# A change to a kernel

A Trainium2 kernel in Tile for eight cores. Each change is traced through the code before it is run; then its result is given, and at the end why.

## The inputs

From the reference program:

~~~python
kernel_name = 'mk_flamingo_gated_d1_seqx_r8_91030b'
~~~

The reference program's inputs, by name, type and shape, before any split over the cores:

~~~text
x: bfloat16 [16, 256, 128]
ctx_512: bfloat16 [16, 1601, 64]
g_xattn: bfloat16 [1]
g_ffn: bfloat16 [1]
L0_xattn_Wk: bfloat16 [128, 128]
L0_xattn_bk: bfloat16 [128]
L0_xattn_Wq: bfloat16 [128, 128]
L0_xattn_bq: bfloat16 [128]
L0_xattn_Wv: bfloat16 [128, 128]
L0_xattn_bv: bfloat16 [128]
L0_xattn_Wck: bfloat16 [64, 128]
L0_xattn_bck: bfloat16 [128]
L0_xattn_Wcq: bfloat16 [128, 128]
L0_xattn_bcq: bfloat16 [128]
L0_xattn_Wcv: bfloat16 [64, 128]
L0_xattn_bcv: bfloat16 [128]
L0_xattn_Wp: bfloat16 [128, 128]
L0_xattn_bp: bfloat16 [128]
L0_ffn_rw1: bfloat16 [128, 512]
L0_ffn_rb1: bfloat16 [512]
L0_ffn_rw2: bfloat16 [512, 8]
L0_ffn_rb2: bfloat16 [8]
L0_ffn_w1: bfloat16 [8, 128, 512]
L0_ffn_b1: bfloat16 [8, 512]
L0_ffn_w2: bfloat16 [8, 512, 128]
L0_ffn_b2: bfloat16 [8, 128]
~~~

## The kernel

This version passes the check below. Parts that the changes do not touch are left out, as marked.

~~~python
import contextlib
from collections import deque
import concourse.bass as bass
import concourse.tile as tile
from concourse import mybir
BF = mybir.dt.bfloat16
F32 = mybir.dt.float32
I32 = mybir.dt.int32
ALU = mybir.AluOpType
ACT = mybir.ActivationFunctionType
AX = mybir.AxisListType
PSUM = bass.MemoryType.PSUM
MESH = ("core_a", "core_b", "hbm")
H, D, C, T = 16, 8, 128, 256
NB = 2
UB = 12
LAG = 2
SC = 1.0 / (8.0 ** 0.5)
SAFE = 70.0
def input_shard_spec():
    return {"x": (MESH, None, None), "ctx_512": (MESH, None, None)}
def kernel(tc, ins, outs):
    nc = tc.nc
    out = outs[0]
    V, S, G, PE, SP = nc.vector, nc.scalar, nc.gpsimd, nc.tensor, nc.sync
    with contextlib.ExitStack() as st:
        cp = st.enter_context(tc.tile_pool(name="const", bufs=1))
        wk = st.enter_context(tc.tile_pool(name="work", bufs=2))
        pp = st.enter_context(tc.tile_pool(name="probs", bufs=8))
        hp = st.enter_context(tc.tile_pool(name="hp", bufs=5))
        pa = st.enter_context(tc.tile_pool(name="pa", bufs=1, space=PSUM))
        banks = {nm: pa.tile([128, 512], F32, name=nm) for nm in ("acc", "bg")}
        slots = {"acc": (3, 144), "bg": (1, 512)}
        ps_stack = contextlib.ExitStack()
        ps = ps_stack.enter_context(tc.tile_pool(name="ps", bufs=2, space=PSUM))
        def sc_tile(name):
            return ps.tile([128, UB, 128], F32, name=name, tag="sc")
        def carve(bank, shape, dt, slot=0):
            w = slots[bank][1]
            lo = slot * w
# ... lines 41 to 51 left out
            return ap
        def bg_tile(shape, dt, name):
            return carve("bg", shape, dt)
        def acc_tile(shape, dt, slot):
            return carve("acc", shape, dt, slot)
        x_sb = cp.tile([128, 4, C], BF, name="x_sb")
        x_v = ins["x"][:].rearrange("b s c -> (b s) c").rearrange("(t p) c -> p t c", p=128)
        ctx = [cp.tile([128, 13, 64], BF, name=f"ctx{b}") for b in range(NB)]
        Wckv = cp.tile([128, 2, 256], BF, name="Wckv")
        def load_ctx(b, eng):
            eng.dma_start(out=ctx[b][:, 0:12, :], in_=ins["ctx_512"][b, 0:1536, :].rearrange("(p k) c -> p k c", k=12))
        def load_ctx_tail(b, eng):
            eng.dma_start(out=ctx[b][0:65, 12, :], in_=ins["ctx_512"][b, 1536:1601, :])
        def load_w(nm, eng, rows=128, cols=128):
            t = cp.tile([rows, cols], BF, name="w_" + nm)
            eng.dma_start(out=t[:], in_=ins[nm][:, :])
            return t
        def load_col(nm, eng):
            t = cp.tile([128, 1], BF, name="c_" + nm)
            eng.dma_start(out=t[:], in_=ins[nm][:].unsqueeze(1))
            return t
        SP.dma_start(out=x_sb[:, 0, :], in_=x_v[:, 0, :])
        load_ctx(0, SP)
        warm = cp.tile([128, 1], F32, name="warm")
# ... lines 76 to 97 left out
        g2 = cp.tile([128, 2], BF, name="g2")
        SP.dma_start(out=g2[:, 0:1], in_=ins["g_xattn"][:].unsqueeze(0).broadcast_to([128, 1]))
        SP.dma_start(out=g2[:, 1:2], in_=ins["g_ffn"][:].unsqueeze(0).broadcast_to([128, 1]))
        bp = cp.tile([1, 128], BF, name="bp")
        SP.dma_start(out=bp[:], in_=ins["L0_xattn_bp"][:].unsqueeze(0))
        rb2 = cp.tile([1, 8], BF, name="rb2")
        SP.dma_start(out=rb2[:], in_=ins["L0_ffn_rb2"][:].unsqueeze(0))
        b2 = cp.tile([8, 128], BF, name="b2")
        SP.dma_start(out=b2[:], in_=ins["L0_ffn_b2"][:, :])
        w1raw = cp.tile([128, 9, 512], BF, name="w1raw")
        w127 = cp.tile([128, 9, 512], BF, name="w127")
# ... lines 109 to 112 left out
        w2 = cp.tile([128, 8, 4, C], BF, name="w2")
        for e in range(8):
            SP.dma_start(out=w2[:, e], in_=ins["L0_ffn_w2"][e].rearrange("(k p) c -> p k c", p=128))
        rw2 = cp.tile([128, 4, 8], BF, name="rw2")
        SP.dma_start(out=rw2[:], in_=ins["L0_ffn_rw2"][:].rearrange("(k p) e -> p k e", p=128))
        hmask = cp.tile([128, H], F32, name="hmask")
        G.memset(hmask[:], 1.0)
        G.affine_select(out=hmask[:], in_=hmask[:], pattern=[[-8, H]], compare_op=ALU.is_ge, fill=0.0, base=0, channel_multiplier=1)
        G.affine_select(out=hmask[:], in_=hmask[:], pattern=[[8, H]], compare_op=ALU.is_ge, fill=0.0, base=7, channel_multiplier=-1)
        hm = cp.tile([128, H, 128], BF, name="hm")
        for h0 in range(0, H, 8):
            S.copy(out=hm[:, h0:h0 + 8, :], in_=hmask[:, h0:h0 + 8].unsqueeze(2).broadcast_to([128, 8, 128]))
        hmb = cp.tile([128, H], BF, name="hmb")
        ident = cp.tile([128, 128], BF, name="ident")
        V.memset(ident[:], 1.0)
        G.affine_select(out=ident[:], in_=ident[:], pattern=[[-1, 128]], compare_op=ALU.is_equal, fill=0.0, base=0, channel_multiplier=1)
        zer = cp.tile([128, 512], BF, name="zer")
        V.memset(zer[:], 0.0)
        ones1 = cp.tile([1, 128], BF, name="ones1")
        G.memset(ones1[:], 1.0)
        twos1 = cp.tile([1, 128], BF, name="twos1")
        G.memset(twos1[:], 2.0)
        v9c_all = cp.tile([128, NB * 12, H, 9], BF, name="v9c")
        v9c = [v9c_all[:, 12 * b:12 * b + 12] for b in range(NB)]
        v9s = cp.tile([128, 4, H, 9], BF, name="v9s")
        v9t = [cp.tile([128, 8, 2, 9], BF, name=f"v9t{b}") for b in range(NB)]
        v9l = [cp.tile([16, H, 9], BF, name=f"v9l{b}") for b in range(NB)]
# ... lines 140 to 147 left out
        yfix = cp.tile([128, 4 * H, 8], BF, name="yfix")
        G.memset(yfix[:], 0.0)
        fixm = cp.tile([128, C], I32, name="fixm")
        G.memset(fixm[:], 0)
        causal = cp.tile([128, 2, 256], F32, name="causal")
        G.memset(causal[:], 0.0)
        for u in range(2):
            G.affine_select(out=causal[:, u, :], in_=causal[:, u, :], pattern=[[-1, 256]], compare_op=ALU.is_ge, fill=-1e30, base=128 * u, channel_multiplier=1)
        def ln_parts(src, dst, n, tagp):
            mv = cp.tile([128, n, 2], F32, name=tagp + "mv")
            var = cp.tile([128, n], F32, name=tagp + "var")
            y = cp.tile([128, n], F32, name=tagp + "y")
            tmp = cp.tile([128, n], F32, name=tagp + "tmp")
            sts = cp.tile([128, n, 6], F32, name=tagp + "st")
            def stats():
                for t in range(n):
                    V.bn_stats(out=sts[:, t, :], in_=src(t))
                for t in range(n):
                    V.bn_aggr(out=mv[:, t, :], in_=sts[:, t, :])
            def guess():
                V.tensor_scalar(out=var[:], in0=mv[:, :, 1], scalar1=1e-5, scalar2=None, op0=ALU.add)
                V.tensor_scalar(out=y[:].bitcast(I32), in0=var[:].bitcast(I32), scalar1=1, scalar2=None, op0=ALU.logical_shift_right)
                V.tensor_scalar(out=y[:].bitcast(I32), in0=y[:].bitcast(I32), scalar1=-1, scalar2=0x5F3759DF, op0=ALU.mult, op1=ALU.add)
            def newton():
                V.tensor_mul(out=tmp[:], in0=y[:], in1=y[:])
                V.scalar_tensor_tensor(out=tmp[:], in0=tmp[:], scalar=-0.5, in1=var[:], op0=ALU.mult, op1=ALU.mult)
                V.scalar_tensor_tensor(out=y[:], in0=tmp[:], scalar=1.5, in1=y[:], op0=ALU.add, op1=ALU.mult)
            def norm():
                for t in range(n):
                    V.tensor_scalar(out=dst(t), in0=src(t), scalar1=mv[:, t, 0:1], scalar2=y[:, t:t + 1], op0=ALU.subtract, op1=ALU.mult)
            return [stats, lambda: [guess(), newton()], newton, norm]
        def layer_norm(src, dst, n, tagp):
            for f in ln_parts(src, dst, n, tagp):
                f()
        xn = cp.tile([128, 4, C], BF, name="xn")
        xT = cp.tile([128, 512], BF, name="xT")
        bias_f = {}
        def fcol(nm, col):
            t = cp.tile([128, 1], F32, name="f_" + nm)
            V.tensor_copy(out=t[:], in_=col[:])
            bias_f[nm] = t
        kT = cp.tile([128, 512], BF, name="kT")
        qT = cp.tile([128, 512], BF, name="qT")
        cqT = cp.tile([128, 512], BF, name="cqT")
        cqbd = [cp.tile([128, H, 128], BF, name=f"cqbd{t}") for t in range(4)]
        qbd = [cp.tile([128, H, 128], BF, name=f"qbd{t}") for t in range(4)]
        def transpose_x(t0, n):
            p = bg_tile([128, n * 128], BF, "ptx")
            for t in range(t0, t0 + n):
                PE.transpose(out=p[:, (t - t0) * 128:(t - t0 + 1) * 128], in_=xn[:, t, :], identity=ident[:])
            V.tensor_copy(out=xT[:, t0 * 128:(t0 + n) * 128], in_=p)
        def proj(W, bias, dst, lo, n):
            p = bg_tile([128, 512], F32, "pproj")
            PE.matmul(p[:, 0:n], W[:], xT[:, lo:lo + n], start=True, stop=True)
            V.tensor_scalar(out=dst[:, lo:lo + n], in0=p[:, 0:n], scalar1=bias_f[bias][:], scalar2=None, op0=ALU.add)
        def blockdiag(dst, src, t, h0, n):
            V.tensor_tensor(out=dst[t][:, h0:h0 + n, :], in0=src[:, t * 128:(t + 1) * 128].unsqueeze(1).broadcast_to([128, n, 128]), in1=hm[:, h0:h0 + n, :], op=ALU.mult)
        def vproj():
            p = bg_tile([128, 4, 128], F32, "pv")
            for t in range(4):
                PE.matmul(p[:, t, :], xT[:, t * 128:(t + 1) * 128], Wv[:], start=True, stop=True)
            V.tensor_copy(out=v9s[:, :, :, 0:8], in_=p.rearrange("p t (h d) -> p t h d", d=8))
        cT_all = cp.tile([128, NB, 7 * 128], BF, name="cT")
        cT = [cT_all[:, b, :].rearrange("p (m f) -> p m f", f=128) for b in range(NB)]
        ckT_all = cp.tile([128, NB, 1601], BF, name="ckT")
        ckT = [ckT_all[:, b, :] for b in range(NB)]
        klbd = [cp.tile([128, H], BF, name=f"klbd{b}") for b in range(NB)]
        Pm = [cp.tile([16, 256], BF, name=f"Pm{b}") for b in range(NB)]
        def copy(eng, out, in_):
            if eng is S:
                S.copy(out=out, in_=in_)
            else:
                eng.tensor_copy(out=out, in_=in_)
        def ctx_tr(b, pt, eng):
            for m in range(6):
                PE.transpose(out=pt[:, m, :], in_=ctx[b][:, 2 * m:2 * m + 2, :].rearrange("p k c -> p (k c)"), identity=ident[:])
            if b:
                PE.transpose(out=pt[0:64, 6, 0:65], in_=ctx[b][0:65, 12, :], identity=ident[0:65, 0:65])
            copy(eng, cT[b][:, 0:6, :], pt[:, 0:6, :])
            if b:
                copy(eng, cT[b][0:64, 6, 0:65], pt[0:64, 6, 0:65])
        def ctx_k(b, lo, hi, p, eng):
            a = lo
            while a < hi:
                hf, m = divmod(a, 6)
                w = min(4, hi - a, 6 - m)
                PE.matmul(p[:, (a - lo) * 128:(a - lo + w) * 128], Wckv[:, hf, 0:128], cT[b][:, m:m + w, :], start=True, stop=True)
                a += w
            o = ckT[b][:, lo * 128:hi * 128]
            if eng is S:
                S.activation(out=o, in_=p[:, 0:(hi - lo) * 128], func=ACT.Identity, bias=bias_f["bck"][:])
            else:
                V.tensor_scalar(out=o, in0=p[:, 0:(hi - lo) * 128], scalar1=bias_f["bck"][:], scalar2=None, op0=ALU.add)
        def ctx_v(b, j0):
            p = bg_tile([128, 4, 128], F32, "pcv")
            for j in range(j0, j0 + 4):
                hf, m = divmod(j, 6)
                PE.matmul(p[:, j - j0, :], cT[b][:, m, :], Wckv[:, hf, 128:256], start=True, stop=True)
            V.tensor_copy(out=v9c[b][:, j0:j0 + 4, :, 0:8], in_=p.rearrange("p j (h d) -> p j h d", d=8))
        def ctx_tr_tail(b):
            pt = bg_tile([128, 128], BF, "ptt")
            PE.transpose(out=pt[0:64, 0:65], in_=ctx[b][0:65, 12, :], identity=ident[0:65, 0:65])
            V.tensor_copy(out=cT[b][0:64, 6, 0:65], in_=pt[0:64, 0:65])
        cls = [cp.tile([64, 16], BF, name=f"cl{b}") for b in range(NB)]
        def ctx_last(b):
            V.tensor_copy(out=cls[b][:], in_=cT[b][0:64, 6, 64:65].broadcast_to([64, 16]))
        def ctx_tail(b):
# ... lines 255 to 265 left out
            klf = wk.tile([128, 1], F32, name="klf", tag="klf")
            V.tensor_copy(out=klf[:], in_=ckT[b][:, 1600:1601])
            V.tensor_scalar(out=klbd[b][:], in0=hmask[:], scalar1=klf[:], scalar2=None, op0=ALU.mult)
        def mini(b):
            p = bg_tile([16, 256], F32, "pmini")
            PE.matmul(p[:], klbd[b][:], cqT[:, b * T:(b + 1) * T], start=True, stop=True)
            S.activation(out=Pm[b][:], in_=p[:], func=ACT.Exp, scale=SC)
        cksq = [cp.tile([128, 1601], BF, name=f"cksq{b}") for b in range(NB)]
        sq = cp.tile([128, 3, 512], BF, name="sq")
        mxs = cp.tile([128, 8, H], BF, name="mxs")
        safe = cp.tile([1, 1], I32, name="safe")
        def square_ctx(b):
            V.tensor_mul(out=cksq[b][:], in0=ckT[b], in1=ckT[b])
        def square_x(*js):
            for i in js:
                src = (kT, cqT, qT)[i]
                V.tensor_mul(out=sq[:, i, :], in0=src[:], in1=src[:])
        def bound_ctx(b):
            p = bg_tile([128, 13, H], F32, "pbc")
            for j in range(13):
                lo = min(j * 128, 1601 - 128)
                PE.matmul(p[:, j, :], cksq[b][:, lo:lo + 128], hmb[:], start=True, stop=True)
            V.tensor_reduce(out=mxs[:, b, :], in_=p.rearrange("p j h -> p h j"), axis=AX.X, op=ALU.max)
        def bound_x():
            p = bg_tile([128, 12, H], F32, "pbx")
            for i in range(3):
                for t in range(4):
                    PE.matmul(p[:, 4 * i + t, :], sq[:, i, t * 128:(t + 1) * 128], hmb[:], start=True, stop=True)
            V.tensor_reduce(out=mxs[:, 2:8, :], in_=p.rearrange("p (g c) h -> p g h c", c=2), axis=AX.X, op=ALU.max)
        col = cp.tile([128, 1], BF, name="col")
        def bound_col():
            p = bg_tile([128, 128], BF, "pbt")
            PE.transpose(out=p, in_=mxs[:].rearrange("p g h -> p (g h)"), identity=ident[:])
            V.tensor_reduce(out=col[:], in_=p, axis=AX.X, op=ALU.max)
        def bound_flag():
            p = bg_tile([1, 128], F32, "pbr")
            PE.matmul(p, col[:], ident[:], start=True, stop=True)
            row = wk.tile([1, 128], F32, name="brow", tag="brow")
            V.tensor_copy(out=row[:], in_=p)
            pr = wk.tile([1, 64], F32, name="bprod", tag="bprod")
            V.tensor_mul(out=pr[:], in0=row[:, 0:64], in1=row[:, 64:128])
            mx = wk.tile([1, 1], F32, name="bmax", tag="bmax")
            V.tensor_reduce(out=mx[:], in_=pr[:], axis=AX.X, op=ALU.max)
            V.tensor_scalar(out=safe[:], in0=mx[:], scalar1=(SAFE / SC) ** 2, scalar2=None, op0=ALU.is_le)
        def true_max_attention():
            V.memset(fixm[:], 1)
            def one(shape, dt, nm):
                return wk.tile(shape, dt, name=nm, tag=nm, bufs=1)
            def flat(ap):
                return ap.rearrange("p a f -> p (a f)")
            with tc.For_i(0, 4 * H, hint_engines=()) as i:
                h, t, b = i % H, i // H, i // (2 * H)
# ... lines 318 to 324 left out
                for kind in ("s", "c"):
                    nk, keys = (13, 1601) if kind == "c" else (2, 256)
                    q = one([128, 128], BF, "qf")
                    V.tensor_mul(out=q[:], in0=(cqT if kind == "c" else qT)[:, bass.ds(t * 128, 128)], in1=flat(hm[:, bass.ds(h, 1), :]))
                    kk = kb if kind == "c" else ks
                    sv = one([128, 1601], F32, "svf")
                    v = one([128, 13, 9], BF, "vf")
                    for lo in range(0, keys, 512):
# ... lines 333 to 335 left out
                        if kind == "s":
                            V.tensor_add(out=sv[:, 0:256], in0=p[:, 0:256], in1=flat(causal[:, bass.ds(t % 2, 1), :]))
                        else:
                            V.tensor_copy(out=sv[:, lo:lo + n], in_=p[:, 0:n])
                    if kind == "s":
                        V.tensor_copy(out=v[:, 0:2, :], in_=v9s[:, bass.ds(b * 2, 2), bass.ds(h, 1), :].rearrange("p j a d -> p j (a d)"))
                    else:
                        p = bg_tile([65, 128], F32, "pf")
                        PE.matmul(p, cb[:], Wckv[0:64, 0, 128:256], start=True, stop=True)
# ... lines 345 to 347 left out
                    m = one([128, 1], F32, "mf")
                    V.tensor_reduce(out=m[:], in_=sv[:, 0:keys], axis=AX.X, op=ALU.max)
                    V.tensor_scalar(out=m[:], in0=m[:], scalar1=-SC, scalar2=None, op0=ALU.mult)
                    P = one([128, 1601], BF, "Pf")
                    S.activation(out=P[:, 0:keys], in_=sv[:, 0:keys], func=ACT.Exp, scale=SC, bias=m[:])
                    PT = one([128, 13, 128], BF, "PTf")
                    for j0 in range(0, nk, 8):
                        p = bg_tile([128, 8, 128], BF, "pf")
                        js = range(j0, min(j0 + 8, nk))
                        for j in js:
                            w = min(128, keys - j * 128)
                            PE.transpose(out=p[0:w, j - j0, :], in_=P[:, j * 128:j * 128 + w], identity=ident[:])
                        full = len([j for j in js if j < 12])
                        V.tensor_copy(out=PT[:, j0:j0 + full, :], in_=p[:, 0:full, :])
                        if js[-1] == 12:
# ... lines 363 to 369 left out
                    y = one([128, 8], F32, "yf" + kind)
                    V.tensor_scalar(out=y[:], in0=o[:, 0:8], scalar1=r[:], scalar2=None, op0=ALU.mult)
                    ys.append(y)
                V.tensor_add(out=flat(yfix[:, bass.ds(i, 1), :]), in0=ys[0][:], in1=ys[1][:])
        tg = cp.tile([128, 2], F32, name="tg")
        def gates():
            S.activation(out=tg[:], in_=g2[:], func=ACT.Tanh)
        w1p = cp.tile([128, 9, 512], BF, name="w1p")
        def prep_w1(e):
            G.tensor_sub(out=w1p[:, e, :], in0=w1raw[:, e, :], in1=w127[:, e, :])
            if e == 8:
                SP.dma_start(out=w1p[127:128, 8, :], in_=ins["L0_ffn_rb1"][:].unsqueeze(0))
            if e == 7:
                SP.dma_start(out=w1p[127:128, 0:8, :], in_=ins["L0_ffn_b1"][:, :].unsqueeze(0))
        crow = cp.tile([1, 128], BF, name="crow")
        bs = cp.tile([128, 1], BF, name="bs")
        def prep_small():
            V.tensor_add(out=bs[:], in0=bv[:], in1=bcv[:])
            V.tensor_scalar(out=htf[:], in0=tg[:, 1:2], scalar1=0.5, scalar2=None, op0=ALU.mult)
        def prep_crow():
            p = bg_tile([1, 128], F32, "pcr")
            PE.matmul(p[:], bs[:], Wp[:], start=True, stop=True)
            V.tensor_add(out=crow[:], in0=p[:], in1=bp[:])
        x2 = cp.tile([128, 4, C], F32, name="x2")
        xn2 = cp.tile([128, 4, C], BF, name="xn2")
        x2T = [cp.tile([128, 128], BF, name=f"x2T{t}") for t in range(4)]
        ysc = {}
        def normalise(t, kind, acc):
            if (t, kind) != (3, "c"):
                raw = wk.tile([128, H, 9], F32, name="raw" + kind, tag="raw" + kind)
                V.tensor_copy(out=raw[:], in_=acc)
                if t < 3:
                    V.memset(acc, 0.0)
                acc = raw[:]
            ysc[t, kind] = acc
        def divide(t, kind):
            acc = ysc[t, kind]
            rec = wk.tile([128, H], F32, name="rec", tag="rec")
            V.reciprocal(out=rec[:], in_=acc[:, :, 8])
            y = wk.tile([128, H, 8], F32, name="y" + kind, tag="y" + kind)
            V.tensor_mul(out=y[:], in0=acc[:, :, 0:8], in1=rec[:].unsqueeze(2).broadcast_to([128, H, 8]))
            ysc[t, kind] = y
        def chain(t):
            st_ = {}
            def a():
                if t < 3:
                    divide(t, "s")
                divide(t, "c")
                y = wk.tile([128, C], BF, name="yb", tag="yb")
                V.tensor_add(out=y[:], in0=ysc[t, "c"][:].rearrange("p h d -> p (h d)"), in1=ysc[t, "s"][:].rearrange("p h d -> p (h d)"))
                V.copy_predicated(out=y[:], mask=fixm[:], data=yfix[:, t * H:(t + 1) * H, :].rearrange("p h d -> p (h d)"))
                st_["y"] = y
            def b():
                pt = bg_tile([128, 128], BF, "pty")
                PE.transpose(out=pt, in_=st_["y"][:], identity=ident[:])
                yT = wk.tile([128, 128], BF, name="yT", tag="yT")
                V.tensor_copy(out=yT[:], in_=pt)
                st_["yT"] = yT
            def c():
                need("crow")
                po = bg_tile([128, 128], F32, "po")
                PE.matmul(po, st_["yT"][:], Wp[:], start=True, stop=False)
                PE.matmul(po, ones1[:], crow[:], start=False, stop=True)
                V.scalar_tensor_tensor(out=x2[:, t, :], in0=po, scalar=tg[:, 0:1], in1=x_sb[:, t, :], op0=ALU.mult, op1=ALU.add)
                lp[0]()
            lp = ln_parts(lambda _: x2[:, t, :], lambda _: xn2[:, t, :], 1, f"ln2{t}")
            def c2():
                lp[1]()
            def c3():
                lp[2]()
                lp[3]()
                V.memset(xn2[:, t, 127:128], 1.0)
            def d():
                p2 = bg_tile([128, 128], BF, "pt2")
                PE.transpose(out=p2, in_=xn2[:, t, :], identity=ident[:])
                V.tensor_copy(out=x2T[t][:], in_=p2)
            return [(a, 0), (b, 1), (c, 1), (c2, 0), (c3, 0), (d, 1)]
        out_sb = cp.tile([128, 4, C], BF, name="out_sb")
        oacc = cp.tile([128, 4, C], F32, name="oacc")
        we = cp.tile([128, 4, 8], F32, name="we")
        htf = cp.tile([128, 1], F32, name="htf")
        def router(t, h, half):
            r = {}
            def a():
                pl = bg_tile([128, 8], F32, "pl")
                for k in range(4):
                    PE.matmul(pl, h()[:, k, :], rw2[:, k, :], start=(k == 0), stop=False)
                PE.matmul(pl, ones1[:] if half == 1.0 else twos1[:], rb2[:], start=False, stop=True)
                lg = wk.tile([128, 8], F32, name="lg", tag="lg")
                V.tensor_copy(out=lg[:], in_=pl)
                mx = wk.tile([128, 8], F32, name="mx", tag="mx")
                V.max(out=mx[:], in_=lg[:])
                dd = wk.tile([128, 1], F32, name="dd", tag="dd")
                V.tensor_sub(out=dd[:], in0=mx[:, 0:1], in1=mx[:, 1:2])
                r.update(lg=lg, mx=mx, dd=dd)
            def b():
                th = wk.tile([128, 1], F32, name="th", tag="th")
                S.activation(out=th[:], in_=r["dd"][:], func=ACT.Tanh, scale=0.5 * half)
                thf = wk.tile([128, 1], F32, name="thf", tag="thf")
                V.tensor_scalar(out=thf[:], in0=th[:], scalar1=tg[:, 1:2], scalar2=None, op0=ALU.mult)
                p2f = wk.tile([128, 1], F32, name="p2f", tag="p2f")
                V.tensor_scalar(out=p2f[:], in0=thf[:], scalar1=-0.5, scalar2=htf[:], op0=ALU.mult, op1=ALU.add)
                wa = wk.tile([128, 8], F32, name="wa", tag="wa")
                wb = wk.tile([128, 8], F32, name="wb", tag="wb")
                V.tensor_scalar(out=wa[:], in0=r["lg"][:], scalar1=r["mx"][:, 1:2], scalar2=p2f[:], op0=ALU.is_ge, op1=ALU.mult)
                V.tensor_scalar(out=wb[:], in0=r["lg"][:], scalar1=r["mx"][:, 0:1], scalar2=thf[:], op0=ALU.is_ge, op1=ALU.mult)
                web = wk.tile([128, 8], BF, name="web", tag="web")
                V.tensor_add(out=web[:], in0=wa[:], in1=wb[:])
                V.tensor_add(out=we[:, t, :], in0=wa[:], in1=wb[:])
                r["web"] = web
            def c():
                pw = bg_tile([8, 128], BF, "pw")
                PE.transpose(out=pw, in_=r["web"][:], identity=ident[:])
                weT = wk.tile([8, 128], BF, name="weT", tag="weT")
                V.tensor_copy(out=weT[:], in_=pw)
                r["weT"] = weT
            def d():
                pq = bg_tile([128, 128], F32, "pq")
                PE.matmul(pq, r["weT"][:], b2[:], start=True, stop=True)
                V.tensor_add(out=oacc[:, t, :], in0=pq, in1=x2[:, t, :] if t < 3 else oacc[:, t, :])
            return [a, b, c, d]
        def router_early(t):
            r = {}
            def hidden():
                p = bg_tile([128, 4, 128], F32, "phe")
                for k in range(4):
                    PE.matmul(p[:, k, :], w1p[:, 8, k * 128:(k + 1) * 128], x2T[t][:], start=True, stop=True)
                r["p"] = p
                mid["v"] = True
            def act():
                r["h"] = hp.tile([128, 4, 128], BF, name="hse", tag="hse", bufs=2)
                th = hp.tile([128, 4, 128], BF, name="tht", tag="tht", bufs=2)
                S.activation(out=th[:], in_=r["p"], func=ACT.Tanh, scale=0.5)
                V.scalar_tensor_tensor(out=r["h"][:], in0=th[:], scalar=1.0, in1=r["p"], op0=ALU.add, op1=ALU.mult)
                mid["v"] = False
            ra, rb, rc, rd = router(t, lambda: r["h"], 0.5)
            return [[(hidden, 1), (act, "pre"), (ra, 1), (rb, "pre"), (rc, 1), (rd, 1)]]
        out_v = out[:].rearrange("b s c -> (b s) c").rearrange("(r t a b) c -> a r t (b c)", r=8, t=4, b=2)
        def gather(t0, n):
            every = cp.tile([64, 8, n, 2 * C], BF, name=f"every{t0}")
            with tc.collective(replica_groups=[list(range(8))], shared_outs=[every[:]], sems=1) as cc:
                (recv,) = cc.sems
                for t in range(n):
                    cc.remote_dma_broadcast_einops(every[:, :, t, :], out_sb[:, t0 + t, :], remote_sem=recv, repeat="R (a b) c -> S a R (b c)", sizes={"a": 64, "b": 2})
                cc.wait_inc(recv, 16 * n, acquire=[every[:]])
            for t in range(n):
                SP.dma_start(out=out_v[:, :, t0 + t, :], in_=every[:, :, t, :])
        bgq = deque()
        cur = deque()
        side = deque()
        done = set()
        clock = {"side": 0}
        mid = {"v": False}
        def add(fn, *args, label=None, w=1):
            bgq.append([(fn, args, label, w)])
        def add_group(fns):
            bgq.append([(f, (), None, w) for f, w in fns])
        def peek():
            if not cur and bgq:
                cur.extend(bgq.popleft())
            return cur[0][3] if cur else None
        def step():
            if peek() is None:
                return 1
            fn, args, label, w = cur.popleft()
            fn(*args)
            if label:
                done.add(label)
            return w
        def pump_pre():
            if peek() == "pre":
                step()
                return True
            return False
        def side_step():
            clock["side"] = 0
            f, w = side.popleft()
            f()
        def pump():
            clock["side"] += 1
            free = "guard" in done and not mid["v"]
            if free and side and side[0][1] and (clock["side"] >= 2 or not (cur or bgq)):
                side_step()
            else:
                for _ in range(2):
                    if peek() == "pre" or step():
                        break
                if free and side and not side[0][1] and not mid["v"]:
                    side_step()
                    return
            if peek() == 0:
                step()
        def flush():
            while cur or bgq or side:
                if side and not mid["v"]:
                    side.popleft()[0]()
                step()
        def need(label):
            while label not in done:
                step()
        def keep_warm(n, src, bank="acc"):
            for _ in range(n):
                PE.matmul(banks[bank][:], zer[:, 0:128], src, start=True, stop=True, skip_group_check=True)
        ms = contextlib.ExitStack()
        ms.enter_context(tc.manual_schedule(engines={mybir.EngineType.PE, mybir.EngineType.Activation, mybir.EngineType.DVE}))
        keep_warm(6, zer[:])
        layer_norm(lambda _: x_sb[:, 0, :], lambda _: xn[:, 0, :], 1, "ln1a")
        pt0 = ps.tile([128, 6, 128], BF, name="pt0", tag="sc")
        for m in range(6):
# ... lines 579 to 584 left out
        pk0 = ps.tile([128, 768], F32, name="pk0", tag="sc")
# ... lines 586 to 589 left out
        PE.matmul(pk0[:, 256:512], Wckv[:, 0, 0:128], cT[0][:, 2:4, :], start=True, stop=True)
        S.activation(out=ckT[0][:, 256:768], in_=pk0[:, 256:768], func=ACT.Identity, bias=bias_f["bck"][:])
        keep_warm(3, cT[0][:, 0:4, :])
        for h0 in range(0, 16, 4):
            blockdiag(cqbd, cqT, 0, h0, 4)
        def bgk():
            return bg_tile([128, 512], F32, "pkh")
        lp = ln_parts(lambda t: x_sb[:, 1 + t, :], lambda t: xn[:, 1 + t, :], 3, "ln1b")
        add(ctx_v, 0, 0, label="cv0_0")
        add(lp[0], w=0)
        add(lambda: ctx_k(0, 6, 10, bgk(), V), label="ck0_6")
        add(lp[1], w=0)
        add(ctx_v, 0, 4, label="cv0_4")
        add(lp[2], w=0)
        add(lambda: ctx_k(0, 10, 12, bgk(), V), label="ck0_10")
        add(lp[3], w=0)
        add(ctx_v, 0, 8, label="cv0_8")
        add(ctx_tr_tail, 0)
        add(ctx_last, 0, w=0)
        add(transpose_x, 1, 3)
        add(ctx_tail, 0)
        add(proj, Wcq, "bcq", cqT, 128, 384, label="tail0")
        add(lambda: [fcol("bq", bq), fcol("bk", bk)], w=0)
        add(proj, Wk, "bk", kT, 0, 512)
        add(proj, Wq, "bq", qT, 0, 512)
        add(vproj)
        add(mini, 0, label="mini0")
        for h0 in range(0, 16, 8):
            add(blockdiag, qbd, qT, 0, h0, 8, label="self0" if h0 else None, w=0)
        for h0 in range(0, 16, 8):
            add(blockdiag, qbd, qT, 1, h0, 8, label="self1" if h0 else None, w=0)
        for h0 in range(0, 16, 8):
            add(blockdiag, cqbd, cqT, 1, h0, 8, label="cross1" if h0 else None, w=0)
        add(square_ctx, 0, w=0)
        add(gates, w="pre")
        add(lambda: ctx_tr(1, bg_tile([128, 7, 128], BF, "ptb"), V))
        add(ctx_last, 1, w=0)
        add(lambda: ctx_k(1, 0, 4, bgk(), V))
        add(square_x, 0, w=0)
        add(lambda: ctx_k(1, 4, 8, bgk(), V))
        add(square_x, 1, 2, w=0)
        add(lambda: ctx_k(1, 8, 12, bgk(), V))
        add(prep_small, w=0)
        add(ctx_tail, 1, label="tail1")
        add(lambda: None)
        add(bound_ctx, 0)
        add(square_ctx, 1, w=0)
# ... lines 637 to 643 left out
        add(prep_crow, label="crow")
        add(mini, 1, label="mini1")
        add(lambda: None, label="flag")
        for t in (2, 3):
            for nm, dst, src in (("self", qbd, qT), ("cross", cqbd, cqT)):
                for h0 in range(0, 16, 8):
                    add(blockdiag, dst, src, t, h0, 8, label=f"{nm}{t}" if h0 else None, w=0)
        done.add("cross0")
        blocks = []
        for t in range(4):
            sl = ([(t, "s0", 0, h) for h in range(H)] if t % 2 else []) + [(t, "sd", 0, h) for h in range(H)]
            cl = [(t, "c", j, h) for j in range(12) for h in range(H)] + [(t, "x", 0, h) for h in range(8)]
            blocks += cl + sl if t == 0 else sl + cl
        left = {}
        for t, kind, j, h in blocks:
            k = (t, "s" if kind[0] == "s" else "c")
            left[k] = left.get(k, 0) + 1
        accs = {}
        def get_acc(t, k):
            if (t, k) not in accs:
                acc = acc_tile([128, H, 9], F32, 0 if k == "c" else (1 if t else 2))
                accs[t, k] = acc
            return accs[t, k]
        def scores(unit):
            s = sc_tile("s")
            i = 0
            while i < len(unit):
                t, kind, j, h = unit[i]
                b = t // 2
                n = 1
                while i + n < len(unit) and (i + n) % 4 and unit[i + n] == (t, kind, j, h + n):
                    n += 1
                if kind == "c":
                    need(f"cross{t}")
                    if b == 0 and j >= 6:
                        need("ck0_6" if j < 10 else "ck0_10")
                    PE.matmul(s[:, i:i + n, :], ckT[b][:, j * 128:j * 128 + 128], cqbd[t][:, h:h + n, :], start=True, stop=True)
                elif kind == "x":
# ... lines 682 to 684 left out
                else:
                    need(f"self{t}")
                    k0 = b * T if kind == "s0" else t * 128
                    PE.matmul(s[:, i:i + n, :], kT[:, k0:k0 + 128], qbd[t][:, h:h + n, :], start=True, stop=True)
                i += n
            return s
        def mask(unit, P):
            i = 0
            while i < len(unit):
                n = 1
                if unit[i][1] == "sd":
                    while i + n < len(unit) and unit[i + n][1] == "sd":
                        n += 1
                    G.affine_select(out=P[:, i:i + n, :], in_=P[:, i:i + n, :], pattern=[[0, n], [1, 128]], compare_op=ALU.is_ge, fill=0.0, base=0, channel_multiplier=-1)
                i += n
        def pvs(unit, P):
            ended = []
            for i, (t, kind, j, h) in enumerate(unit):
                b = t // 2
                k = "s" if kind[0] == "s" else "c"
                acc = get_acc(t, k)
                if kind == "c":
                    if b == 0:
                        need(f"cv0_{j // 4 * 4}")
                    PE.matmul(acc[:, h, :], P[:, i, :], v9c[b][:, j, h, :], start=False, stop=False, skip_group_check=True)
                elif kind == "x":
                    if h == 0:
                        need(f"mini{b}")
                        PE.matmul(acc.rearrange("p h d -> p (h d)"), Pm[b][:, (t % 2) * 128:(t % 2) * 128 + 128], v9l[b][:].rearrange("p h d -> p (h d)"), start=False, stop=False, skip_group_check=True)
                    PE.matmul(acc.rearrange("p (u h) d -> p u h d", u=2)[:, :, h, :], P[:, i, :], v9t[b][:, h], start=False, stop=False, skip_group_check=True)
                else:
                    kt = 2 * b if kind == "s0" else t
                    PE.matmul(acc[:, h, :], P[:, i, :], v9s[:, kt, h, :], start=False, stop=False, skip_group_check=True)
                left[t, k] -= 1
                if left[t, k] == 0:
                    ended.append((t, k, acc))
            for t, k, acc in ended:
                normalise(t, k, acc)
                if left[t, "c"] == 0 and left[t, "s"] == 0 and t < 3:
                    cs = chain(t)
                    side.extend(cs)
                    side.append((lambda t=t: [add_group(g) for g in router_early(t)], 0))
            return bool(ended)
        units = [blocks[i:i + UB] for i in range(0, len(blocks), UB)]
        pend = deque()
        for ui, unit in enumerate(units):
            s = scores(unit)
            if "flag" in done and "guard" not in done:
# ... lines 733 to 735 left out
                done.add("guard")
            n = len(unit)
            P = pp.tile([128, UB, 128], BF, name="P", tag="P")
            pre = pump_pre()
            S.activation(out=P[:, 0:n, :], in_=s[:, 0:n, :], func=ACT.Exp, scale=SC)
            mask(unit, P)
            if 24 <= ui < 33:
                prep_w1((8, 0, 1, 2, 3, 4, 5, 6, 7)[ui - 24])
            pend.append((unit, P))
            masked = any(blk[1] == "sd" for un in units[max(0, ui - 2):ui + 1] for blk in un)
            lag = LAG + 1 if masked else LAG
            if len(pend) > (5 if ui < 8 else lag):
                ended = pvs(*pend.popleft())
                if len(pend) > lag and not ended:
                    pvs(*pend.popleft())
            if not pre:
                pump()
        flush()
        while len(pend) > 1:
            keep_warm(4, zer[:], "bg")
            pvs(*pend.popleft())
        ps_stack.close()
        fh = st.enter_context(tc.tile_pool(name="fh", bufs=2, space=PSUM))
        fo = st.enter_context(tc.tile_pool(name="fo", bufs=2, space=PSUM))
        hid = {}
        pbank = {}
        seq = [(t, e) for t in range(2) for e in range(8)] + [(2, 0), (2, 1), (3, 8)]
        seq += [(2, e) for e in range(2, 8)] + [(3, e) for e in range(8)]
        steps = [f for f, _ in chain(3)]
        r3 = router(3, lambda: hid[3, 8], 1.0)
        at = {0: [steps[0]], 2: [steps[1]], 3: [steps[2]], 4: [steps[3]], 5: [steps[4]], 7: [steps[5]], 11: [r3[0]], 14: [r3[2]], 15: [r3[3]]}
        opair = {"po": None, "held": []}
        def expert_out(t, e):
            if not opair["held"]:
                opair["po"] = fo.tile([128, 2, C], F32, name="poe", tag="poe")
            i = len(opair["held"])
            opair["held"].append((t, e))
            for k in range(4):
                PE.matmul(opair["po"][:, i, :], hid[t, e][:, k, :], w2[:, e, k, :], start=(k == 0), stop=(k == 3))
        def drain_pair():
            for i, (t, e) in enumerate(opair["held"]):
                dst = oacc if e < 7 else out_sb
                V.scalar_tensor_tensor(out=dst[:, t, :], in0=opair["po"][:, i, :], scalar=we[:, t, e:e + 1], in1=(x2 if (t, e) == (3, 0) else oacc)[:, t, :], op0=ALU.mult, op1=ALU.add)
            opair["held"] = []
        outq = deque()
        pairs = [seq[i:i + 2] for i in range(0, len(seq), 2)]
        n = len(pairs)
        for i in range(n + 2):
            if i < n:
                items = pairs[i]
                p = fh.tile([128, 8, 128], F32, name="ph", tag="ph")
                for a, (t, e) in enumerate(items):
                    for k in range(4):
                        PE.matmul(p[:, 4 * a + k, :], w1p[:, e, k * 128:(k + 1) * 128], x2T[t][:], start=True, stop=True)
                h = hp.tile([128, 8, 128], BF, name="hT", tag="hT")
                m = 4 * len(items)
                if i == 0:
                    divide(3, "s")
                    pvs(*pend.popleft())
                if i == 1:
                    keep_warm(2, zer[:], "bg")
                if i == 12:
                    r3[1]()
                S.activation(out=h[:, 0:m, :], in_=p[:, 0:m, :], func=ACT.Silu)
                for a, (t, e) in enumerate(items):
                    hid[t, e] = h[:, 4 * a:4 * a + 4, :]
                outq.append(items)
            for f in at.get(i, []):
                f()
            if i >= 2:
                items = [it for it in outq.popleft() if it[1] < 8]
                for t, e in items:
                    expert_out(t, e)
                drain_pair()
                for t, e in items:
                    if e == 7 and t:
                        gather(*{1: (0, 2), 2: (2, 1), 3: (3, 1)}[t])
        ms.close()
~~~

## The check

Each version is built for the chip and then run in the instruction-level simulator with its race detector on. The run must end, and the outputs must be finite and agree with the reference within bounds. A version can fail by a data race, a semaphore race, a deadlock, NaN or inf, wrong values, a read of memory that it has not written, or a refusal by the build. The simulator fills memory that was never written with NaN and refuses most reads of bytes that still belong to an earlier tile. Tile gives a tile its slot at its first write; tiles of one tag take their slots in the order in which the code first writes them, while other ready work may be reordered; a deadlock over slots is found when the kernel is built.

## Change 1, to the kernel above

~~~diff
--- before.py
+++ after.py
@@ -159,26 +159,26 @@
             y = cp.tile([128, n], F32, name=tagp + "y")
             tmp = cp.tile([128, n], F32, name=tagp + "tmp")
             sts = cp.tile([128, n, 6], F32, name=tagp + "st")
-            def stats():
-                for t in range(n):
-                    V.bn_stats(out=sts[:, t, :], in_=src(t))
-                for t in range(n):
-                    V.bn_aggr(out=mv[:, t, :], in_=sts[:, t, :])
-            def guess():
-                V.tensor_scalar(out=var[:], in0=mv[:, :, 1], scalar1=1e-5, scalar2=None, op0=ALU.add)
-                V.tensor_scalar(out=y[:].bitcast(I32), in0=var[:].bitcast(I32), scalar1=1, scalar2=None, op0=ALU.logical_shift_right)
-                V.tensor_scalar(out=y[:].bitcast(I32), in0=y[:].bitcast(I32), scalar1=-1, scalar2=0x5F3759DF, op0=ALU.mult, op1=ALU.add)
-            def newton():
-                V.tensor_mul(out=tmp[:], in0=y[:], in1=y[:])
-                V.scalar_tensor_tensor(out=tmp[:], in0=tmp[:], scalar=-0.5, in1=var[:], op0=ALU.mult, op1=ALU.mult)
-                V.scalar_tensor_tensor(out=y[:], in0=tmp[:], scalar=1.5, in1=y[:], op0=ALU.add, op1=ALU.mult)
-            def norm():
-                for t in range(n):
-                    V.tensor_scalar(out=dst(t), in0=src(t), scalar1=mv[:, t, 0:1], scalar2=y[:, t:t + 1], op0=ALU.subtract, op1=ALU.mult)
-            return [stats, lambda: [guess(), newton()], newton, norm]
+            stats = [lambda t=t: V.bn_stats(out=sts[:, t, :], in_=src(t)) for t in range(n)]
+            stats += [lambda t=t: V.bn_aggr(out=mv[:, t, :], in_=sts[:, t, :]) for t in range(n)]
+            guess = [
+                lambda: V.tensor_scalar(out=var[:], in0=mv[:, :, 1], scalar1=1e-5, scalar2=None, op0=ALU.add),
+                lambda: V.tensor_scalar(out=y[:].bitcast(I32), in0=var[:].bitcast(I32), scalar1=1, scalar2=None, op0=ALU.logical_shift_right),
+                lambda: V.tensor_scalar(out=y[:].bitcast(I32), in0=y[:].bitcast(I32), scalar1=-1, scalar2=0x5F3759DF, op0=ALU.mult, op1=ALU.add),
+            ]
+            newton = [
+                lambda: V.tensor_mul(out=tmp[:], in0=y[:], in1=y[:]),
+                lambda: V.scalar_tensor_tensor(out=tmp[:], in0=tmp[:], scalar=-0.5, in1=var[:], op0=ALU.mult, op1=ALU.mult),
+                lambda: V.scalar_tensor_tensor(out=y[:], in0=tmp[:], scalar=1.5, in1=y[:], op0=ALU.add, op1=ALU.mult),
+            ]
+            norm = [lambda t=t: V.tensor_scalar(out=dst(t), in0=src(t), scalar1=mv[:, t, 0:1], scalar2=y[:, t:t + 1], op0=ALU.subtract, op1=ALU.mult) for t in range(n)]
+            return [stats, guess + newton, newton, norm]
+        def run(ops):
+            for f in ops:
+                f()
         def layer_norm(src, dst, n, tagp):
-            for f in ln_parts(src, dst, n, tagp):
-                f()
+            for ops in ln_parts(src, dst, n, tagp):
+                run(ops)
         xn = cp.tile([128, 4, C], BF, name="xn")
         xT = cp.tile([128, 512], BF, name="xT")
         bias_f = {}
@@ -390,6 +390,7 @@
             p = bg_tile([1, 128], F32, "pcr")
             PE.matmul(p[:], bs[:], Wp[:], start=True, stop=True)
             V.tensor_add(out=crow[:], in0=p[:], in1=bp[:])
+        dveq = deque()
         x2 = cp.tile([128, 4, C], F32, name="x2")
         xn2 = cp.tile([128, 4, C], BF, name="xn2")
         x2T = [cp.tile([128, 128], BF, name=f"x2T{t}") for t in range(4)]
@@ -425,19 +426,22 @@
                 yT = wk.tile([128, 128], BF, name="yT", tag="yT")
                 V.tensor_copy(out=yT[:], in_=pt)
                 st_["yT"] = yT
-            def c():
+            def c(late=False):
                 need("crow")
                 po = bg_tile([128, 128], F32, "po")
                 PE.matmul(po, st_["yT"][:], Wp[:], start=True, stop=False)
                 PE.matmul(po, ones1[:], crow[:], start=False, stop=True)
                 V.scalar_tensor_tensor(out=x2[:, t, :], in0=po, scalar=tg[:, 0:1], in1=x_sb[:, t, :], op0=ALU.mult, op1=ALU.add)
-                lp[0]()
+                if late:
+                    dveq.extend(lp[0] + lp[1] + lp[2] + lp[3])
+                    dveq.append(lambda: V.memset(xn2[:, t, 127:128], 1.0))
+                else:
+                    run(lp[0])
             lp = ln_parts(lambda _: x2[:, t, :], lambda _: xn2[:, t, :], 1, f"ln2{t}")
             def c2():
-                lp[1]()
+                run(lp[1])
             def c3():
-                lp[2]()
-                lp[3]()
+                run(lp[2] + lp[3])
                 V.memset(xn2[:, t, 127:128], 1.0)
             def d():
                 p2 = bg_tile([128, 128], BF, "pt2")
@@ -448,35 +452,40 @@
         oacc = cp.tile([128, 4, C], F32, name="oacc")
         we = cp.tile([128, 4, 8], F32, name="we")
         htf = cp.tile([128, 1], F32, name="htf")
-        def router(t, h, half):
+        def router(t, h, half, late=False):
             r = {}
+            def defer(ops):
+                if late:
+                    dveq.extend(ops)
+                else:
+                    run(ops)
+            def small(nm, w=1, dt=F32):
+                return wk.tile([128, w], dt, name=nm, tag=nm)
             def a():
                 pl = bg_tile([128, 8], F32, "pl")
                 for k in range(4):
                     PE.matmul(pl, h()[:, k, :], rw2[:, k, :], start=(k == 0), stop=False)
                 PE.matmul(pl, ones1[:] if half == 1.0 else twos1[:], rb2[:], start=False, stop=True)
-                lg = wk.tile([128, 8], F32, name="lg", tag="lg")
-                V.tensor_copy(out=lg[:], in_=pl)
-                mx = wk.tile([128, 8], F32, name="mx", tag="mx")
-                V.max(out=mx[:], in_=lg[:])
-                dd = wk.tile([128, 1], F32, name="dd", tag="dd")
-                V.tensor_sub(out=dd[:], in0=mx[:, 0:1], in1=mx[:, 1:2])
+                lg, mx, dd = small("lg", 8), small("mx", 8), small("dd")
                 r.update(lg=lg, mx=mx, dd=dd)
+                defer([
+                    lambda: V.tensor_copy(out=lg[:], in_=pl),
+                    lambda: V.max(out=mx[:], in_=lg[:]),
+                    lambda: V.tensor_sub(out=dd[:], in0=mx[:, 0:1], in1=mx[:, 1:2]),
+                ])
             def b():
-                th = wk.tile([128, 1], F32, name="th", tag="th")
+                th, thf, p2f = small("th"), small("thf"), small("p2f")
+                wa, wb, web = small("wa", 8), small("wb", 8), small("web", 8, BF)
                 S.activation(out=th[:], in_=r["dd"][:], func=ACT.Tanh, scale=0.5 * half)
-                thf = wk.tile([128, 1], F32, name="thf", tag="thf")
-                V.tensor_scalar(out=thf[:], in0=th[:], scalar1=tg[:, 1:2], scalar2=None, op0=ALU.mult)
-                p2f = wk.tile([128, 1], F32, name="p2f", tag="p2f")
-                V.tensor_scalar(out=p2f[:], in0=thf[:], scalar1=-0.5, scalar2=htf[:], op0=ALU.mult, op1=ALU.add)
-                wa = wk.tile([128, 8], F32, name="wa", tag="wa")
-                wb = wk.tile([128, 8], F32, name="wb", tag="wb")
-                V.tensor_scalar(out=wa[:], in0=r["lg"][:], scalar1=r["mx"][:, 1:2], scalar2=p2f[:], op0=ALU.is_ge, op1=ALU.mult)
-                V.tensor_scalar(out=wb[:], in0=r["lg"][:], scalar1=r["mx"][:, 0:1], scalar2=thf[:], op0=ALU.is_ge, op1=ALU.mult)
-                web = wk.tile([128, 8], BF, name="web", tag="web")
-                V.tensor_add(out=web[:], in0=wa[:], in1=wb[:])
-                V.tensor_add(out=we[:, t, :], in0=wa[:], in1=wb[:])
                 r["web"] = web
+                defer([
+                    lambda: V.tensor_scalar(out=thf[:], in0=th[:], scalar1=tg[:, 1:2], scalar2=None, op0=ALU.mult),
+                    lambda: V.tensor_scalar(out=p2f[:], in0=thf[:], scalar1=-0.5, scalar2=htf[:], op0=ALU.mult, op1=ALU.add),
+                    lambda: V.tensor_scalar(out=wb[:], in0=r["lg"][:], scalar1=r["mx"][:, 0:1], scalar2=thf[:], op0=ALU.is_ge, op1=ALU.mult),
+                    lambda: V.tensor_scalar(out=wa[:], in0=r["lg"][:], scalar1=r["mx"][:, 1:2], scalar2=p2f[:], op0=ALU.is_ge, op1=ALU.mult),
+                    lambda: V.tensor_add(out=we[:, t, :], in0=wa[:], in1=wb[:]),
+                    lambda: V.tensor_add(out=web[:], in0=wa[:], in1=wb[:]),
+                ])
             def c():
                 pw = bg_tile([8, 128], BF, "pw")
                 PE.transpose(out=pw, in_=r["web"][:], identity=ident[:])
@@ -596,13 +605,13 @@
             return bg_tile([128, 512], F32, "pkh")
         lp = ln_parts(lambda t: x_sb[:, 1 + t, :], lambda t: xn[:, 1 + t, :], 3, "ln1b")
         add(ctx_v, 0, 0, label="cv0_0")
-        add(lp[0], w=0)
+        add(run, lp[0], w=0)
         add(lambda: ctx_k(0, 6, 10, bgk(), V), label="ck0_6")
-        add(lp[1], w=0)
+        add(run, lp[1], w=0)
         add(ctx_v, 0, 4, label="cv0_4")
-        add(lp[2], w=0)
+        add(run, lp[2], w=0)
         add(lambda: ctx_k(0, 10, 12, bgk(), V), label="ck0_10")
-        add(lp[3], w=0)
+        add(run, lp[3], w=0)
         add(ctx_v, 0, 8, label="cv0_8")
         add(ctx_tr_tail, 0)
         add(ctx_last, 0, w=0)
@@ -762,8 +771,8 @@
         seq = [(t, e) for t in range(2) for e in range(8)] + [(2, 0), (2, 1), (3, 8)]
         seq += [(2, e) for e in range(2, 8)] + [(3, e) for e in range(8)]
         steps = [f for f, _ in chain(3)]
-        r3 = router(3, lambda: hid[3, 8], 1.0)
-        at = {0: [steps[0]], 2: [steps[1]], 3: [steps[2]], 4: [steps[3]], 5: [steps[4]], 7: [steps[5]], 11: [r3[0]], 14: [r3[2]], 15: [r3[3]]}
+        r3 = router(3, lambda: hid[3, 8], 1.0, late=True)
+        at = {0: [steps[0]], 2: [steps[1]], 3: [lambda: steps[2](late=True)], 8: [steps[5]], 11: [r3[0]], 14: [r3[2]], 15: [r3[3]]}
         opair = {"po": None, "held": []}
         def expert_out(t, e):
             if not opair["held"]:
@@ -772,10 +781,14 @@
             opair["held"].append((t, e))
             for k in range(4):
                 PE.matmul(opair["po"][:, i, :], hid[t, e][:, k, :], w2[:, e, k, :], start=(k == 0), stop=(k == 3))
+        def small_op():
+            if dveq:
+                dveq.popleft()()
         def drain_pair():
             for i, (t, e) in enumerate(opair["held"]):
                 dst = oacc if e < 7 else out_sb
                 V.scalar_tensor_tensor(out=dst[:, t, :], in0=opair["po"][:, i, :], scalar=we[:, t, e:e + 1], in1=(x2 if (t, e) == (3, 0) else oacc)[:, t, :], op0=ALU.mult, op1=ALU.add)
+                small_op()
             opair["held"] = []
         outq = deque()
         pairs = [seq[i:i + 2] for i in range(0, len(seq), 2)]
@@ -807,6 +820,8 @@
                 for t, e in items:
                     expert_out(t, e)
                 drain_pair()
+                for _ in range(3 - len(items)):
+                    small_op()
                 for t, e in items:
                     if e == 7 and t:
                         gather(*{1: (0, 2), 2: (2, 1), 3: (3, 1)}[t])
~~~

### Trace

1. The hunks, in order.
 - `ln_parts` returns four lists of lambdas in place of four callables; `run(ops)` and `layer_norm` follow. Tiles: `mv`, `var`, `y`, `tmp`, `sts`.
 - `dveq = deque()` is added.
 - `chain.c` gains `late`: it queues the LN operations and the memset of `xn2[:, t, 127:128]`. `c2` and `c3` call `run`.
 - `router` gains `late`, `defer` and `small`. Tags `lg mx dd th thf p2f wa wb web` stay, `wb` now precedes `wa`, and `we` precedes `web`.
 - The `ln1b` adds become `add(run, lp[k], w=0)`.
 - In the tail, `r3` is late, `at` loses entries 4 and 5, and `steps[5]` moves from 7 to 8.
 - `small_op` is called after each drained item and `3 - len(items)` more times per trip.

2. Lists of `ln_parts` at n=3: `stats` has bn_stats for t=0,1,2, then bn_aggr for t=0,1,2, each with `t=t` bound. `guess` has 3 entries, `newton` 3, and `norm` 3 with `t=t`. The returned order is stats, guess+newton, newton, norm. Is a Newton pass lost or doubled? The old list also ran one inside the second part and one as the third. The operands are identical, including the scalar reads `mv[:, t, 0:1]` and `y[:, t:t + 1]`. Closed.

3. `add(run, lp[0], w=0)` stores `args = (lp[0],)`, and `step` calls `fn(*args)`, so `run` gets the list. The argument is evaluated at the call, so later rebinding of `lp` has no effect. `run` is defined before either use. `chain.c` names an `lp` assigned after it in the same function, and the call comes later. Closed.

4. Early path, t=0..2. The side queue calls `f()`, so `late=False`: `c` runs stats, `c2` guess and newton, `c3` newton, norm and memset. `router_early` leaves `late` at its default, so `defer` runs at once. In `b`, `p2f` is written before `wa` reads it, `thf` before `p2f` and `wb`, and both `wa` and `wb` before the two adds. The order change breaks no dependence.

5. Could calling `small(...)` for six tiles ahead of their writes upset slots? A slot is taken at first write. Each tag has its own two slots and one tile per router call, and within each tag the order is still by call. `dd` is written by the `tensor_sub` before `S.activation(out=th[:], in_=r["dd"][:]...)` in the early case. No cycle over slots arises.

6. The pairs. `seq` has 16 + 3 + 6 + 8 = 33 entries, so n = 17 and i runs 0..18. Pairs 0..7 cover t=0,1. Pair 8 is (2,0),(2,1); 9 is (3,8),(2,2); 10 is (2,3),(2,4); 11 is (2,5),(2,6); 12 is (2,7),(3,0); 13 is (3,1),(3,2); 14 is (3,3),(3,4); 15 is (3,5),(3,6); 16 is (3,7). Trip i drains pair i-2. Two items give 2 + 1 small operations, one item gives 1 + 2, so three per trip from i=2.

7. Late layer norm. At i=2 the queue is empty, and `small_op` tests `if dveq`. At i=3 `steps[2](late=True)` issues both matmuls to `po` and reads `po` at once into `x2[:, 3, :]`, so the bg bank is not held by the queue. It queues 2 + 6 + 3 + 1 + 1 = 13 operations. `at` runs before the drain, so 3 leave at i=3, 6 by i=4, 9 by i=5, 12 by i=6, and the thirteenth, the memset of column 127, at i=7.

8. Does `steps[5]` read `xn2[:, 3, :]` before norm has written it? Norm is the twelfth operation (i=6), the memset the thirteenth (i=7), and the transpose is at i=8. Its copy writes `x2T[3]` in the same trip. The first reader is expert (3,8) in pair 9, whose fh matmuls are at the top of trip 9. Written one trip before; closed. The removed `steps[3]` and `steps[4]` carried exactly guess, two newtons, norm and memset, all now in the queue.

9. Late router `a` at i=11. `hid[3, 8]` comes from trip 9; its hT tile has 5 buffers, and trips 10 and 11 allocate two more, so neither has to wait for its slot. `pl` sits in bg with its read deferred. Does anything write bg before that read? After `at`, trip 11 runs `expert_out` into `fo`, then drains (2,2): the STT, `lg` copy, then two more operations, `max` and `tensor_sub`. `keep_warm(..., "bg")` here is only at i=1. The next bg use is `pw` at i=14. `pl` is read first.

10. `r3[1]` at i=12 runs before the Silu. `dd` was issued at i=11, so the Tanh has a traced writer. Six operations join an empty queue. Trip 12 issues thf, p2f, wb; trip 13 issues wa after (2,5), we after (2,6), then web. Had any been left, `r3[2]` at i=14 would read an unwritten `web`; the queue is empty by then. Its transpose sees `web` written.

11. First reader of `we[:, 3, 0:1]`: (3,0), drained at i=14, after `we` at i=13. That drain writes `oacc[:, 3, :]` from `x2[:, 3, :]`. At i=15 `r3[3]` adds `pq` to that `oacc`, before (3,1) and (3,2) drain in the same trip. The accumulation over t=3 is complete: b2 term once, experts 0..7 once each.

12. Interleaving with drains. The stt operations between queued ones touch `oacc`/`out_sb` for t=0..2 while the LN operations touch only the `ln23` tiles, `x2[:, 3]` and `xn2[:, 3]`. The Trainium skill's page on VectorE warns that its DRAIN does not make a same-engine read-after-write safe; these accesses all go through tracked tiles, at the time each lambda is called, so semaphores are generated for them as for any other instruction. Every queued SBUF operand starts at partition 0, so no two inputs start in different quadrants.

13. Operand legality. The queued `tensor_copy` from `pl` reads PSUM on VectorE into SBUF fp32, one PSUM input. The `web` tile keeps BF16 [128, 8], matching `ident` for the transpose. Sizes per tag are unchanged, so space does not grow.

14. Gathers: (1,7) drains at i=9, (2,7) at i=14, (3,7) at i=18. Each gather follows its `out_sb` writes; the extra small operations before it touch other tiles. Collective semaphores are untouched.

15. Weighing: no fault was found. The riskiest new access is the transpose of `xn2[:, 3, :]` at i=8 after 13 deferred operations, closed by three `small_op` calls per trip, which empty the queue at i=7. The next is the deferred read of `pl`, closed by the three calls in trip 11 before any bg writer. The omitted lines of `carve` are not needed for these counts. The forecast is that the version passes.

Verdict before the run: it passes the check (chance of passing: 93 in 100).

### Result

The version passed the check.

## Why change 1 passed

A near version read memory that it had not written, or went out of bounds:

~~~text
concourse.bass_interp.WorkerFailure: Worker process crashed during simulation: 1 (exit code 1), 2 (exit code 1), 3 (exit code 1), 4 (exit code 1), 5 (exit code 1), 6 (exit code 1), 7 (exit code 1), 8 (exit code 1)
Worker 1 raised RuntimeError: Attempt to read data for sbuf tensor dd_2544 (id: 302) accessed memory that's potentially conflicting with
- dd_1786 (line 463, id: 225)
(The other workers' errors are in this exception's `raised`, and on stderr.)
~~~

From that version to this one:

~~~diff
--- before.py
+++ after.py
@@ -821,5 +821,6 @@
                     expert_out(t, e)
                 drain_pair()
-                small_op()
+                for _ in range(3 - len(items)):
+                    small_op()
                 for t, e in items:
                     if e == 7 and t:
~~~

The weakest point is `dd` of the late router. `r3[0]` at i=11 only queues the `lg` copy, `V.max` and the `tensor_sub` that writes `dd`. `r3[1]` at i=12 issues the Tanh on `r["dd"]` before that trip's drain. So all three must leave the queue during trip 11.

Trip 11 drains pair 9, (3,8) and (2,2). The filter `it[1] < 8` leaves one item. `drain_pair` then gives one `small_op`, and `for _ in range(3 - len(items))` gives two more: copy, max, subtraction. The queue was empty before, since its 13 earlier operations were gone by i=7.

The near version called `small_op()` once after the drain. A trip with two items still gave three, but trip 11 gave 1 + 1 = 2. The `tensor_sub` stayed queued when the Tanh read `dd`. The message names that read: `dd_2544` against the older `dd_1786`. Tag `dd` has two slots, so the older tile is likely that of router t=1.

The rule is that a tile should be written, in code order, before its first reader is issued; otherwise, in a slot that an earlier tile wrote, the bytes still count as the earlier tile's, and the simulator refuses most such reads. It comes from the stated check and the message. The near version on a chip was not run.

The trace in hindsight. The forecast was right. The deciding count is in step 9, which gives trip 11 the copy and "then two more operations, `max` and `tensor_sub`", and in step 10, "`dd` was issued at i=11". Recounting confirms 33 entries, 17 pairs, 13 layer-norm operations and six later ones in trips 12 and 13. 

Step 15 ranks the transpose at i=8 as riskiest, but trips 3 to 7 have two items each, so the near version also empties the queue by i=7. Its other named risk, `pl`, needs just the first call of trip 11. The thin margin was `dd`, which needs the third. The pass settles for the simulator that deferred reads and writes are tracked when called. No finding rested on left-out lines.

To carry over. When operations are queued and released by a count per trip, find the trip with the fewest items and check that the producer has left the queue before the first reader outside it is issued.
